# Longer gather-to-scatter lag, pieced accumulator initialisation, narrower output projection, and a reordered PE and ScalarE schedule

A Trainium2 kernel in raw Bass, reviewed for correctness before it was run.

## The reference

~~~python
import numpy as np
import jax
import jax.numpy as jnp
def _softmax(x, axis=-1):
    return jax.nn.softmax(x, axis=axis)
def _gelu(x):
    return jax.nn.gelu(x, approximate=True)
def _silu(x):
    return jax.nn.silu(x)
def _sigmoid(x):
    return jax.nn.sigmoid(x)
def _layernorm(x, axis=-1, eps=1e-05):
    m = jnp.mean(x, axis=axis, keepdims=True)
    v = jnp.var(x, axis=axis, keepdims=True)
    return (x - m) / jnp.sqrt(v + eps)
def _scatter_add(tgt, idx, src, axis=0):
    return tgt.at[idx].add(src)
def _segment_sum(src, seg, n):
    return jax.ops.segment_sum(src, seg, n)
kernel_name = 'mk_gnn_resnorm_d1_gnn_r32_950bf6'
def setup_inputs(seed: int=0):
    np.random.seed(seed)
    _w = jnp.asarray
    def _rec_inputs():
        import jax
        import jax.numpy as jnp
        _gk = jax.random.key(seed)
        x = -0.000202 + 1 * jax.random.normal(jax.random.fold_in(_gk, 1), (50000, 128), jnp.float32)
        src = jax.random.randint(jax.random.fold_in(_gk, 2), (50000,), 0, 50000, jnp.int32)
        dst = jnp.minimum((50000 * jax.random.uniform(jax.random.fold_in(_gk, 3), (50000,)) ** 2.0).astype(jnp.int32), 49999)
        _o = jnp.argsort(dst, stable=True)
        src = src[_o]
        dst = dst[_o]
        edge_attr_3 = -0.000451519 + 1.00018 * jax.random.normal(jax.random.fold_in(_gk, 12), (50000, 3), jnp.float32)
        edge_weight = jax.random.uniform(jax.random.fold_in(_gk, 13), (50000,), jnp.float32, 0.0, 0.999998)
        return (x, src, dst, edge_attr_3, edge_weight)
    x, src, dst, edge_attr_3, edge_weight = _rec_inputs()
    def _L0_gnn_setup():
        import jax, jax.numpy as jnp
        import numpy as np
        N = 50000
        E = 25000
        MUL = 32
        NB = 8
        R_MAX = 1.0
        AVG = 16.0
        SQ3 = 3.0 ** 0.5
        def _radial_embedding(r):
            x = jnp.clip(r / R_MAX, 0.0, 1.0)
            centers = jnp.arange(NB, dtype=jnp.float32) / (NB - 1)
            sigma = 1.0 / (NB - 1)
            emb = jnp.exp(-0.5 * ((x[:, None] - centers[None, :]) / sigma) ** 2)
            emb = emb * NB ** 0.5 * (r <= R_MAX).astype(jnp.float32)[:, None]
            return emb
        key = jax.random.key(seed)
        k = jax.random.split(key, 12)
        inp = {'node_feats': jax.random.normal(k[0], (N, 4 * MUL), dtype=jnp.float32), 'edge_vec': jax.random.normal(k[1], (E, 3), dtype=jnp.float32), 'edge_length': jax.random.uniform(k[2], (E,), dtype=jnp.float32), 'senders': jax.random.randint(k[3], (E,), 0, N, dtype=jnp.int32), 'receivers': jax.random.randint(k[4], (E,), 0, N, dtype=jnp.int32), 'num_nodes': N, 'W_up0': jax.random.normal(k[5], (MUL, MUL), dtype=jnp.float32), 'W_up1': jax.random.normal(k[6], (MUL, MUL), dtype=jnp.float32), 'mlp_w0': jax.random.normal(k[7], (NB, 64), dtype=jnp.float32) / NB ** 0.5, 'mlp_b0': jnp.zeros((64,), dtype=jnp.float32), 'mlp_w1': jax.random.normal(k[8], (64, 64), dtype=jnp.float32) / 8.0, 'mlp_b1': jnp.zeros((64,), dtype=jnp.float32), 'mlp_w2': jax.random.normal(k[9], (64, 4 * MUL), dtype=jnp.float32) / 8.0, 'mlp_b2': jnp.zeros((4 * MUL,), dtype=jnp.float32), 'W_out0': jax.random.normal(k[10], (2 * MUL, MUL), dtype=jnp.float32), 'W_out1': jax.random.normal(k[11], (2 * MUL, MUL), dtype=jnp.float32)}
        return inp
    _L0_gnn_all = _L0_gnn_setup()
    _L0_gnn_in = {k: v for k, v in _L0_gnn_all.items() if k in ('W_up0', 'W_up1', 'mlp_w0', 'mlp_b0', 'mlp_w1', 'mlp_b1', 'mlp_w2', 'mlp_b2', 'W_out0', 'W_out1')}
    del _L0_gnn_all
    return {'x': x, 'src': src, 'dst': dst, 'edge_attr_3': edge_attr_3, 'edge_weight': edge_weight, 'L0_gnn_W_up0': _L0_gnn_in['W_up0'], 'L0_gnn_W_up1': _L0_gnn_in['W_up1'], 'L0_gnn_mlp_w0': _L0_gnn_in['mlp_w0'], 'L0_gnn_mlp_b0': _L0_gnn_in['mlp_b0'], 'L0_gnn_mlp_w1': _L0_gnn_in['mlp_w1'], 'L0_gnn_mlp_b1': _L0_gnn_in['mlp_b1'], 'L0_gnn_mlp_w2': _L0_gnn_in['mlp_w2'], 'L0_gnn_mlp_b2': _L0_gnn_in['mlp_b2'], 'L0_gnn_W_out0': _L0_gnn_in['W_out0'], 'L0_gnn_W_out1': _L0_gnn_in['W_out1']}
def reference(x, src, dst, edge_attr_3, edge_weight, L0_gnn_W_up0, L0_gnn_W_up1, L0_gnn_mlp_w0, L0_gnn_mlp_b0, L0_gnn_mlp_w1, L0_gnn_mlp_b1, L0_gnn_mlp_w2, L0_gnn_mlp_b2, L0_gnn_W_out0, L0_gnn_W_out1):
    import jax
    import jax.numpy as jnp
    def _L0_gnn_ref(node_feats, edge_vec, edge_length, senders, receivers, num_nodes, W_up0, W_up1, mlp_w0, mlp_b0, mlp_w1, mlp_b1, mlp_w2, mlp_b2, W_out0, W_out1):
        import jax, jax.numpy as jnp
        import numpy as np
        N = 50000
        E = 25000
        MUL = 32
        NB = 8
        R_MAX = 1.0
        AVG = 16.0
        SQ3 = 3.0 ** 0.5
        def _radial_embedding(r):
            x = jnp.clip(r / R_MAX, 0.0, 1.0)
            centers = jnp.arange(NB, dtype=jnp.float32) / (NB - 1)
            sigma = 1.0 / (NB - 1)
            emb = jnp.exp(-0.5 * ((x[:, None] - centers[None, :]) / sigma) ** 2)
            emb = emb * NB ** 0.5 * (r <= R_MAX).astype(jnp.float32)[:, None]
            return emb
        f32 = jnp.float32
        rhat = edge_vec / (jnp.linalg.norm(edge_vec, axis=-1, keepdims=True) + 1e-12)
        Y1 = SQ3 * rhat
        emb = _radial_embedding(edge_length)
        h = jax.nn.silu(emb @ mlp_w0 + mlp_b0)
        h = jax.nn.silu(h @ mlp_w1 + mlp_b1)
        w = (h @ mlp_w2 + mlp_b2).reshape(-1, 4, MUL)
        s = node_feats[:, :MUL]
        v = node_feats[:, MUL:].reshape(-1, MUL, 3)
        xs = s @ W_up0 / f32(MUL) ** 0.5
        xv = jnp.einsum('nmc,mk->nkc', v, W_up1) / f32(MUL) ** 0.5
        ss = xs[senders]
        vv = xv[senders]
        m0 = w[:, 0] * ss
        m1 = w[:, 1][:, :, None] * ss[:, :, None] * Y1[:, None, :]
        m2 = w[:, 2][:, :, None] * vv
        m3 = w[:, 3] * (jnp.einsum('emc,ec->em', vv, Y1) / SQ3)
        mid_s = jnp.concatenate([m0, m3], axis=1)
        mid_v = jnp.concatenate([m1, m2], axis=1)
        msg_s = jax.ops.segment_sum(mid_s, receivers, num_segments=num_nodes)
        msg_v = jax.ops.segment_sum(mid_v, receivers, num_segments=num_nodes)
        out_s = msg_s @ W_out0 / f32(2 * MUL) ** 0.5
        out_v = jnp.einsum('nmc,mk->nkc', msg_v, W_out1) / f32(2 * MUL) ** 0.5
        out = jnp.concatenate([out_s, out_v.reshape(-1, 3 * MUL)], axis=1)
        return out / max(AVG, 1e-08)
    x = _layernorm(x + _L0_gnn_ref(x, edge_attr_3, edge_weight, src, dst, 50000, L0_gnn_W_up0, L0_gnn_W_up1, L0_gnn_mlp_w0, L0_gnn_mlp_b0, L0_gnn_mlp_w1, L0_gnn_mlp_b1, L0_gnn_mlp_w2, L0_gnn_mlp_b2, L0_gnn_W_out0, L0_gnn_W_out1), axis=-1)
    return x
_drawn_inputs = setup_inputs
def setup_inputs(seed=0):
    import zlib
    import numpy as np
    out = dict(_drawn_inputs(seed))
    spreads = {'L0_gnn_mlp_b0': (0.0, 0.8), 'L0_gnn_mlp_b1': (0.0, 0.8), 'L0_gnn_mlp_b2': (0.0, 0.8)}
    factors = {'edge_attr_3': 3.121,
     'edge_weight': 3.14,
     'L0_gnn_W_up0': 3.032,
     'L0_gnn_W_up1': 2.972,
     'L0_gnn_W_out0': 4.398}
    for name, (base, spread) in spreads.items():
        noise = np.random.default_rng([zlib.crc32(name.encode()), seed]).standard_normal(out[name].shape)
        drawn = base * np.exp(spread * noise) if base else spread * noise
        out[name] = jnp.asarray(drawn.astype(out[name].dtype))
    for name, factor in factors.items():
        out[name] = (out[name] * factor).astype(out[name].dtype)
    return out
~~~

## The kernel before

This version passed the check below.

~~~python
from contextlib import ExitStack
import concourse.bass as bass
from concourse import mybir
from concourse.alu_op_type import AluOpType as ALU
F32 = mybir.dt.float32
I32 = mybir.dt.int32
ACT = mybir.ActivationFunctionType
AX_X = mybir.AxisListType.X
P = 128
N = 50000
E = 50000
D = 128
MUL = 32
NB = 8
HID = 64
AVG = 16.0
EPS = 1e-5
PITCH = -(-E // P)
LAST = E - (P - 1) * PITCH
G = 4
UNITS = -(-PITCH // G)
UNITS += UNITS % 2
TILES = UNITS * G
LAG = 3
LONE = 9
MIDW = 9 * MUL
ROWS = 13
CHUNK = P * ROWS
CHUNKS = N // CHUNK
REST = N - CHUNKS * CHUNK
ZCOLS = 2500
assert (LONE + LAG) % 2 == 0 and UNITS > LONE + LAG
assert N * D % (P * ZCOLS) == 0 and CHUNKS % 2 == 0 and REST <= P
def bass_gnn(nc, x, src, dst, edge_vec, edge_len, W_up0, W_up1, w0, b0, w1, b1, w2, b2, W_out0, W_out1, out):
    acc = [nc.dram_tensor(f"acc{m}", (N + P, D), F32, kind="Internal").ap() for m in range(2)]
    ctx = ExitStack()
    with ctx:
        def sb(name, shape, dt=F32):
            return ctx.enter_context(nc.sbuf_tensor(name, shape, dt))
        def psum(name, shape):
            return ctx.enter_context(nc.psum_tensor(name, shape, F32))
        def sem(name):
            return ctx.enter_context(nc.semaphore(name))
        ident = sb("ident", [P, P])
        earlier = sb("earlier", [P, P])
        dump_row = sb("dump_row", [P, TILES], I32)
        dump_rowf = sb("dump_rowf", [P, G])
        zeros = sb("zeros", [P, ZCOLS])
        centers = sb("centers", [P, NB])
        up_raw = sb("up_raw", [P, D])
        up = sb("up", [P, D])
        mlp0 = sb("mlp0", [G * NB, 2, 2 * HID])
        mlp1 = sb("mlp1", [2 * HID, 2 * HID])
        mlp2 = sb("mlp2", [2 * HID, 2, D])
        bias0 = sb("bias0", [2 * HID, 1])
        bias1 = sb("bias1", [2 * HID, 1])
        bias2 = sb("bias2", [P, D])
        out_raw = sb("out_raw", [P, 2, D])
        outw = sb("outw", [P, 2, D])
        src_all = sb("src_all", [P, TILES], I32)
        dst_int = sb("dst_int", [P, TILES], I32)
        dst_all = sb("dst_all", [P, TILES])
        index = sb("index", [P, UNITS + LAG, 2, G], I32)
        vec_all = sb("vec_all", [P, TILES, 3])
        vec_sq = sb("vec_sq", [P, TILES, 3])
        norm = sb("norm", [P, TILES])
        len_all = sb("len_all", [P, TILES])
        len_clip = sb("len_clip", [P, TILES])
        basis_all = sb("basis_all", [P, TILES, NB])
        index_now = sb("index_now", [P, 2, 2, G], I32)
        sender = sb("sender", [P, 2, G, D])
        basis = sb("basis", [P, 2, G * NB])
        dst_now = sb("dst_now", [P, 2, G])
        basisT = sb("basisT", [G * NB, 2, P])
        senderT = sb("senderT", [P, 2, G * P])
        hid0 = sb("hid0", [2 * HID, 2, 2 * P])
        hid1 = sb("hid1", [2 * HID, 2, 2 * P])
        same = sb("same", [P, 2, G, P])
        junk = sb("junk", [P, 2, G, P])
        count = sb("count", [P, 2, G])
        rowf = sb("rowf", [P, 2, G])
        wts = sb("wts", [P, 2, G, D])
        mid = sb("mid", [P, 2, G, MIDW])
        proj = sb("proj", [P, 2, G, 3 * MUL])
        dot = sb("dot", [P, 2, G, MUL])
        sumT = sb("sumT", [P, 2, G, 2, P])
        msg = sb("msg", [P, 2, G, D])
        part0 = sb("part0", [P, 2, ROWS, D])
        part1 = sb("part1", [P, 2, ROWS, D])
        total = sb("total", [P, 2, ROWS, D])
        normed = sb("normed", [P, 2, ROWS, D])
        stats = sb("stats", [P, 2, ROWS, 6])
        mean = sb("mean", [P, 2, ROWS])
        half_gap = sb("half_gap", [P, 2, ROWS])
        gap_sq = sb("gap_sq", [P, 2, ROWS])
        var = sb("var", [P, 2, ROWS])
        std = sb("std", [P, 2, ROWS])
        rstd = sb("rstd", [P, 2, ROWS])
        shift = sb("shift", [P, 2, ROWS])
        eps = sb("eps", [P, 1])
        ps_hid = psum("ps_hid", [P, 4, P])
        ps_sT = psum("ps_sT", [P, G * P])
        ps_up = psum("ps_up", [P, G, D])
        ps_wts = psum("ps_wts", [P, G, D])
        ps_dst = psum("ps_dst", [P, G, P])
        ps_sum = [psum(f"ps_sum{r}", [P, 2, 2, P]) for r in range(2)]
        ps_msg = psum("ps_msg", [P, G, D])
        cleared = sem("cleared")
        consts = sem("consts")
        loaded = sem("loaded")
        edges_in = sem("edges_in")
        acc_init = [sem(f"acc_init{m}") for m in range(2)]
        dve_pre = sem("dve_pre")
        act_pre = sem("act_pre")
        prepared = sem("prepared")
        weights = sem("weights")
        zeroed = sem("zeroed")
        index_in = sem("index_in")
        pool_staged = sem("pool_staged")
        pool_passed = sem("pool_passed")
        gathered = [sem(f"gathered{b}") for b in range(2)]
        basis_staged = sem("basis_staged")
        basisT_ps = sem("basisT_ps")
        senderT_ps = sem("senderT_ps")
        dst_ps = sem("dst_ps")
        basisT_ready = sem("basisT_ready")
        senderT_ready = sem("senderT_ready")
        hid0_ps = sem("hid0_ps")
        hid0_ready = sem("hid0_ready")
        hid1_ps = sem("hid1_ps")
        hid1_ready = sem("hid1_ready")
        up_ps = sem("up_ps")
        wts_ps = sem("wts_ps")
        same_ready = sem("same_ready")
        rows_ready = sem("rows_ready")
        dve_step = sem("dve_step")
        dve_step_dot = sem("dve_step_dot")
        wts_ready = sem("wts_ready")
        mid_ready = sem("mid_ready")
        sum_ps = [sem(f"sum_ps{r}") for r in range(2)]
        sum_ready = [sem(f"sum_ready{r}") for r in range(2)]
        msg_ps = sem("msg_ps")
        msg_ready = sem("msg_ready")
        scattered = [[sem(f"scattered{b}_{i}") for i in range(G)] for b in range(2)]
        parts_in = [sem(f"parts_in{b}") for b in range(2)]
        total_ready = sem("total_ready")
        stat_step = sem("stat_step")
        var_ready = sem("var_ready")
        std_ready = sem("std_ready")
        shift_ready = sem("shift_ready")
        normed_ready = sem("normed_ready")
        stored = [sem(f"stored{b}") for b in range(2)]
        block = ctx.enter_context(nc.Block())
        WEIGHT_DMAS = 1 + 3 + G + 2 + 2 + 4 + 1 + 4
        ACC_DMAS = [2, 1 + N * D // (P * ZCOLS)]
        SPANS = [(0, 112), (112, 15)]
        def column(v):
            return v.rearrange("(k a) -> k a", a=1)
        def wide(a, axis, n):
            a = a.unsqueeze(axis)
            shape = list(a.shape)
            shape[axis] = n
            return a.broadcast_to(shape)
        @block.sync
        def _(sp):
            sp.wait_ge(zeroed, 1)
            for m in range(2):
                sp.dma_start(acc[m][N:N + P, :], zeros[:, 0:D]).then_inc(acc_init[m], 16)
            for k in range(N * D // (P * ZCOLS)):
                rows = acc[1][0:N, :].rearrange("n d -> (n d)")[k * P * ZCOLS:(k + 1) * P * ZCOLS]
                sp.dma_start(rows.rearrange("(p f) -> p f", p=P), zeros[:, :]).then_inc(acc_init[1], 16)
            sp.dma_start(acc[0][0:N, :].rearrange("n d -> (n d)").rearrange("(p f) -> p f", p=P),
                         x.rearrange("n d -> (n d)").rearrange("(p f) -> p f", p=P)).then_inc(acc_init[0], 16)
            for i in range(2, G):
                for b in range(2):
                    sp.wait_ge(scattered[b][i], 8 * UNITS)
            def load(c, b, first):
                if not first:
                    sp.wait_ge(total_ready, c - 1)
                for part, a in ((part0, acc[0]), (part1, acc[1])):
                    sp.dma_start(part[:, b, :, :].rearrange("p r d -> p (r d)"),
                                 a[bass.ds(c * CHUNK, CHUNK), :].rearrange("(p r) d -> p (r d)", p=P)
                                 ).then_inc(parts_in[b], 16)
            def store(c, b):
                sp.wait_ge(normed_ready, c + 1)
                sp.dma_start(out[bass.ds(c * CHUNK, CHUNK), :].rearrange("(p r) d -> p (r d)", p=P),
                             normed[:, b, :, :].rearrange("p r d -> p (r d)")).then_inc(stored[b], 16)
            load(0, 0, True)
            load(1, 1, True)
            with sp.Fori(0, CHUNKS // 2 - 1) as i:
                for b in range(2):
                    load(2 * i + 2 + b, b, False)
                    store(2 * i + b, b)
            sp.wait_ge(total_ready, CHUNKS - 1)
            for part, a in ((part0, acc[0]), (part1, acc[1])):
                sp.dma_start(part[0:REST, 0, 0, :], a[CHUNKS * CHUNK:N, :]).then_inc(parts_in[0], 16)
            for b in range(2):
                store(CHUNKS - 2 + b, b)
            sp.wait_ge(normed_ready, CHUNKS + 1)
            sp.dma_start(out[CHUNKS * CHUNK:N, :], normed[0:REST, 0, 0, :]).then_inc(stored[0], 16)
            sp.wait_ge(stored[0], 16 * (CHUNKS // 2 + 1))
            sp.wait_ge(stored[1], 16 * (CHUNKS // 2))
        @block.gpsimd
        def _(pool):
            pool.memset(src_all[:, :], 0).then_inc(cleared, 1)
            pool.iota(dump_row[:, :], [[0, TILES]], base=N, channel_multiplier=1).then_inc(cleared, 1)
            pool.memset(len_all[:, :], 0.0).then_inc(cleared, 1)
            pool.memset(vec_all[:, :, :], 0.0).then_inc(cleared, 1)
            pool.wait_ge(cleared, 4)
            pool.tensor_copy(dst_int[:, :], dump_row[:, :]).then_inc(cleared, 1)
            for a in (up_raw[:, :], mlp0[:, :, :], mlp1[:, :], mlp2[:, :, :]):
                pool.memset(a, 0.0)
            pool.memset(out_raw[:, :, :], 0.0).then_inc(consts, 1)
            for k in range(NB):
                pool.memset(centers[:, k:k + 1], k / (NB - 1))
            pool.memset(ident[:, :], 0.0)
            pool.memset(eps[:, :], EPS)
            pool.memset(earlier[:, :], 1.0).then_inc(consts, 1)
            pool.wait_ge(consts, 2)
            pool.affine_select(out=ident[:, :], in_=ident[:, :], compare_op=ALU.not_equal, fill=1.0,
                               base=0, pattern=[[-1, P]], channel_multiplier=1).then_inc(consts, 1)
            pool.affine_select(out=earlier[:, :], in_=earlier[:, :], compare_op=ALU.is_gt, fill=0.0,
                               base=0, pattern=[[-1, P]], channel_multiplier=1).then_inc(consts, 1)
            def stage(s, b, gathers=True, scatters=True, reused=True):
                if reused:
                    pool.wait_ge(gathered[b], 8 * G * ((min(s, UNITS) if isinstance(s, int) else s) - b))
                if scatters:
                    pool.wait_ge(rows_ready, s - LAG + 1)
                first, last = (0 if gathers else 1), (2 if scatters else 1)
                pool.tensor_copy(index_now[:, b, first:last, :], index[:, bass.ds(s, 1), first:last, :]
                                 .rearrange("p s a i -> p (s a) i")).then_inc(pool_staged, 1)
            def step(s, b, gathers=True, scatters=True, reused=True, lone=False, begins=False, following=None):
                v, c = s - LAG, 1 - b
                pool.wait_ge(pool_staged, s + 1)
                if gathers and reused:
                    pool.wait_ge(senderT_ps, s - 1)
                if scatters:
                    pool.wait_ge(msg_ready, v + 1)
                pool.sem_inc(pool_passed, 1)
                for i in range(G):
                    if gathers:
                        pool.indirect_dma_start(sender[:, b, i, :], None, x,
                                                bass.IndirectOffsetOnAxis(ap=index_now[:, b, 0, i:i + 1], axis=0)
                                                ).then_inc(gathered[b], 16)
                    if scatters:
                        back = 1 if lone else 2
                        if i >= back:
                            pool.wait_ge(scattered[c][i - back], 8 * (v - c) + 16)
                            pool.sem_inc(pool_passed, 1)
                        elif not begins:
                            pool.wait_ge(scattered[b][G + i - back], 8 * (v - c) + 16 * c)
                            pool.sem_inc(pool_passed, 1)
                        m = 1 if lone else i % 2
                        pool.indirect_dma_start(acc[m], bass.IndirectOffsetOnAxis(ap=index_now[:, b, 1, i:i + 1],
                                                                                  axis=0),
                                                msg[:, c, i, :], None, compute_op=ALU.add
                                                ).then_inc(scattered[c][i], 16)
                    if i == 1 and following is not None:
                        stage(s + 1, 1 - b, **following)
            pool.wait_ge(index_in, 1)
            stage(0, 0, scatters=False, reused=False)
            for s in range(LAG):
                step(s, s % 2, scatters=False, reused=s >= 2,
                     following=dict(scatters=s + 1 >= LAG, reused=s + 1 >= 2))
            pool.wait_ge(acc_init[1], 16 * ACC_DMAS[1])
            step(LAG, LAG % 2, lone=True, begins=True, following={})
            with pool.Fori(2, (LONE + LAG) // 2) as j:
                for b in range(2):
                    step(2 * j + b, b, lone=True, following={})
            pool.wait_ge(acc_init[0], 16 * ACC_DMAS[0])
            with pool.Fori((LONE + LAG) // 2, UNITS // 2 - 1) as j:
                for b in range(2):
                    step(2 * j + b, b, following={})
            for s in range(UNITS - 2, UNITS + LAG):
                step(s, s % 2, gathers=s < UNITS,
                     following=dict(gathers=s + 1 < UNITS) if s + 1 < UNITS + LAG else None)
            def add(c, k, rows=ROWS, parts=P):
                b = k % 2
                pool.wait_ge(parts_in[b], c * 16 + 32 - 16 * b)
                if k >= 2:
                    pool.wait_ge(normed_ready, c - 1)
                pool.tensor_tensor(total[0:parts, b, 0:rows, :], part0[0:parts, b, 0:rows, :],
                                   part1[0:parts, b, 0:rows, :], ALU.add).then_inc(total_ready, 1)
            for c in range(2):
                add(c, c)
            with pool.Fori(1, CHUNKS // 2) as j:
                for k in range(2):
                    add(2 * j + k, 2 + k)
            add(CHUNKS, CHUNKS, 1, REST)
        @block.tensor
        def _(pe):
            pe.wait_ge(consts, 4)
            pe.wait_ge(weights, 5)
            pe.wait_ge(loaded, 16 * WEIGHT_DMAS)
            def turn(u, k):
                b = k % 2
                pe.wait_ge(basis_staged, u + 1)
                if k >= 1:
                    pe.wait_ge(hid1_ready, u)
                pe.transpose(ps_hid[0:G * NB, 2, :], basis[:, b, :], ident[:, :]).then_inc(basisT_ps, 1)
                if k >= 1:
                    pe.wait_ge(same_ready, u)
                for i in range(G):
                    mm = pe.transpose(ps_dst[:, i, :], dst_now[:, b, i:i + 1].broadcast_to([P, P]), ident[:, :])
                mm.then_inc(dst_ps, 1)
                pe.wait_ge(gathered[b], u * (16 * G // 2) + 16 * G - 16 * G * b // 2)
                if k >= 1:
                    pe.wait_ge(senderT_ready, u)
                for i in range(G):
                    mm = pe.transpose(ps_sT[:, P * i:P * (i + 1)], sender[:, b, i, :], ident[:, :])
                mm.then_inc(senderT_ps, 1)
            def hidden0(u, k):
                b = k % 2
                pe.wait_ge(basisT_ready, u + 1)
                for q in range(2):
                    mm = pe.matmul(ps_hid[:, q, :], mlp0[:, q, :], basisT[:, b, :], start=True, stop=True)
                mm.then_inc(hid0_ps, 1)
            def hidden1(u, k):
                pe.wait_ge(hid0_ready, u + 1)
                pe.matmul(ps_hid[:, 2:4, :], mlp1[:, :], hid0[:, k % 2, :], start=True, stop=True
                          ).then_inc(hid1_ps, 1)
            def project_up(u, k):
                b = k % 2
                pe.wait_ge(senderT_ready, u + 1)
                if k >= 1:
                    pe.wait_ge(mid_ready, u)
                for i in range(G):
                    mm = pe.matmul(ps_up[:, i, :], senderT[:, b, P * i:P * (i + 1)], up[:, :], start=True, stop=True)
                mm.then_inc(up_ps, 1)
            def radial(u, k):
                b = k % 2
                pe.wait_ge(hid1_ready, u + 1)
                for i in range(G):
                    mm = pe.matmul(ps_wts[:, i, :], hid1[:, b, P * (i // 2):P * (i // 2 + 1)], mlp2[:, i % 2, :],
                                   start=True, stop=True)
                mm.then_inc(wts_ps, 1)
            def sums(v, k, r):
                b = k % 2
                if r == 0:
                    pe.wait_ge(mid_ready, v + 1)
                if k >= 1:
                    pe.wait_ge(sum_ready[r], v)
                for i in range(2):
                    for h in range(2):
                        mm = pe.matmul(ps_sum[r][:, i, h, :], mid[:, b, 2 * r + i, P * h:P * (h + 1)],
                                       same[:, b, 2 * r + i, :], start=True, stop=True)
                mm.then_inc(sum_ps[r], 1)
            def project_out(v, k):
                b = k % 2
                if k >= 1:
                    pe.wait_ge(msg_ready, v)
                for i in range(G):
                    if i % 2 == 0:
                        pe.wait_ge(sum_ready[i // 2], v + 1)
                    for h in range(2):
                        mm = pe.matmul(ps_msg[:, i, :], sumT[:, b, i, h, :], outw[:, h, :],
                                       start=(h == 0), stop=(h == 1))
                mm.then_inc(msg_ps, 1)
            def unit(u, k, tail=False):
                if not tail:
                    turn(u, k)
                    hidden0(u, k)
                if k >= 1:
                    sums(u - 1, k - 1, 0)
                if not tail:
                    hidden1(u, k)
                if k >= 1:
                    sums(u - 1, k - 1, 1)
                    project_out(u - 1, k - 1)
                if not tail:
                    project_up(u, k)
                    radial(u, k)
            for u in range(2):
                unit(u, u)
            with pe.Fori(1, UNITS // 2) as j:
                for k in range(2):
                    unit(2 * j + k, 4 + k)
            unit(UNITS, UNITS, tail=True)
        @block.scalar
        def _(act):
            act.wait_ge(cleared, 5)
            for a, v, w in ((src_all, src, 1), (dst_int, dst, 1), (len_all, edge_len, 1), (vec_all, edge_vec, 3)):
                flat = v if w == 1 else v.rearrange("e c -> (e c)")
                to = a if w == 1 else a[:, :, :].rearrange("p t c -> p (t c)")
                for p0, n in SPANS:
                    act.dma_start(to[p0:p0 + n, 0:PITCH * w],
                                 flat[p0 * PITCH * w:(p0 + n) * PITCH * w].rearrange("(p t) -> p t", p=n)
                                 ).then_inc(edges_in, 16)
                act.dma_start(to[P - 1:P, 0:LAST * w],
                             flat[(P - 1) * PITCH * w:E * w].rearrange("(p t) -> p t", p=1)).then_inc(edges_in, 16)
            act.wait_ge(consts, 1)
            act.dma_start(up_raw[0:MUL, 0:MUL], W_up0).then_inc(loaded, 16)
            for c in range(3):
                rows = up_raw[MUL + c:MUL + c + 3 * (MUL - 1) + 1:3, MUL * (c + 1):MUL * (c + 2)]
                act.dma_start(rows, W_up1).then_inc(loaded, 16)
            for i in range(G):
                act.dma_start(mlp0[NB * i:NB * (i + 1), i // 2, HID * (i % 2):HID * (i % 2 + 1)], w0
                             ).then_inc(loaded, 16)
            for s in range(2):
                half = slice(HID * s, HID * (s + 1))
                act.dma_start(mlp1[half, half], w1).then_inc(loaded, 16)
                act.dma_start(mlp2[half, s, :], w2).then_inc(loaded, 16)
                act.dma_start(bias0[half, :], column(b0)).then_inc(loaded, 16)
                act.dma_start(bias1[half, :], column(b1)).then_inc(loaded, 16)
            act.dma_start(bias2[:, :], b2.partition_broadcast(P)).then_inc(loaded, 16)
            for h in range(2):
                for k in range(2):
                    w = W_out0 if h == 0 and k == 0 else W_out1
                    act.dma_start(out_raw[2 * MUL * k:2 * MUL * (k + 1), h, MUL * (2 * h + k):MUL * (2 * h + k + 1)], w
                                 ).then_inc(loaded, 16)
            act.wait_ge(dve_pre, 1)
            act.activation(norm[:, :], norm[:, :], ACT.Sqrt).then_inc(act_pre, 1)
            act.wait_ge(dve_pre, 4)
            act.activation(basis_all[:, :, :], basis_all[:, :, :], ACT.Square, scale=float(NB - 1)
                           ).then_inc(act_pre, 1)
            act.wait_ge(act_pre, 2)
            act.activation(basis_all[:, :, :], basis_all[:, :, :], ACT.Exp, scale=-0.5).then_inc(act_pre, 1)
            act.wait_ge(loaded, 16 * WEIGHT_DMAS)
            act.mul(up[:, :], up_raw[:, :], MUL ** -0.5).then_inc(weights, 1)
            by = 1.0 / (AVG * (2 * MUL) ** 0.5)
            for k in range(4):
                for h in range(2):
                    rows = slice(MUL * k, MUL * (k + 1))
                    y = 3 ** 0.5 if k == 2 or (k == 0 and h == 1) else 1.0
                    mm = act.mul(outw[rows, h, :], out_raw[rows, h, :], by * y)
                mm.then_inc(weights, 1)
            def stage(u, k):
                b = k % 2
                act.copy(basis[:, b, :].rearrange("p (i k) -> p i k", k=NB), basis_all[:, bass.ds(u * G, G), :])
                act.copy(dst_now[:, b, :], dst_all[:, bass.ds(u * G, G)]).then_inc(basis_staged, 1)
            def sums_out(v, k, r):
                b = k % 2
                act.wait_ge(sum_ps[r], v + 1)
                act.copy(sumT[:, b, 2 * r:2 * r + 2, :, :], ps_sum[r][:, :, :, :]).then_inc(sum_ready[r], 1)
            def msg_out(v, k):
                b = k % 2
                act.wait_ge(msg_ps, v + 1)
                if k >= 2:
                    for i in range(2, G):
                        act.wait_ge(scattered[b][i], 8 * (v - b))
                act.copy(msg[:, b, :, 0:MUL], ps_msg[:, :, 0:MUL])
                act.copy(msg[:, b, :, MUL:D].rearrange("p i (k c) -> p i c k", c=3),
                         ps_msg[:, :, MUL:D].rearrange("p i (c k) -> p i c k", c=3)).then_inc(msg_ready, 1)
            def unit(u, k, tail=False, last=False):
                b = k % 2
                if not tail:
                    act.wait_ge(basisT_ps, u + 1)
                    act.copy(basisT[:, b, :], ps_hid[0:G * NB, 2, :]).then_inc(basisT_ready, 1)
                    act.wait_ge(senderT_ps, u + 1)
                    act.copy(senderT[:, b, :], ps_sT[:, :]).then_inc(senderT_ready, 1)
                    if not last:
                        stage(u + 2, k)
                    act.wait_ge(hid0_ps, u + 1)
                    act.activation(hid0[:, b, :], ps_hid[:, 0:2, :].rearrange("p q e -> p (q e)"), ACT.Silu,
                                   bias=bias0[:, :]).then_inc(hid0_ready, 1)
                if k >= 1:
                    sums_out(u - 1, k - 1, 0)
                if not tail:
                    act.wait_ge(hid1_ps, u + 1)
                    act.activation(hid1[:, b, :], ps_hid[:, 2:4, :].rearrange("p q e -> p (q e)"), ACT.Silu,
                                   bias=bias1[:, :]).then_inc(hid1_ready, 1)
                if k >= 1:
                    sums_out(u - 1, k - 1, 1)
                    msg_out(u - 1, k - 1)
            act.wait_ge(prepared, 3)
            stage(0, 0)
            stage(1, 1)
            for u in range(2):
                unit(u, u)
            with act.Fori(1, UNITS // 2 - 1) as j:
                for k in range(2):
                    unit(2 * j + k, 4 + k)
            for u in range(UNITS - 2, UNITS):
                unit(u, u, last=True)
            unit(UNITS, UNITS, tail=True)
            def normalise(c, k, rows=ROWS, parts=P):
                b = k % 2
                act.wait_ge(var_ready, c + 1)
                act.activation(std[0:parts, b, 0:rows], var[0:parts, b, 0:rows], ACT.Sqrt, bias=eps[0:parts, :]
                               ).then_inc(std_ready, 1)
                act.wait_ge(shift_ready, c + 1)
                if k >= 2:
                    act.wait_ge(stored[b], c * 8 - 8 * b)
                for r in range(rows):
                    mm = act.activation(normed[0:parts, b, r, :], total[0:parts, b, r, :], ACT.Identity,
                                        scale=rstd[0:parts, b, r:r + 1], bias=shift[0:parts, b, r:r + 1])
                mm.then_inc(normed_ready, 1)
            for c in range(2):
                normalise(c, c)
            with act.Fori(1, CHUNKS // 2) as j:
                for k in range(2):
                    normalise(2 * j + k, 2 + k)
            normalise(CHUNKS, CHUNKS, 1, REST)
        @block.vector
        def _(dve):
            dve.memset(zeros[:, :], 0.0).then_inc(zeroed, 1)
            dve.wait_ge(edges_in, 16 * 12)
            dve.tensor_copy(index[:, 0:UNITS, 0, :], src_all[:, :].rearrange("p (s i) -> p s i", i=G)
                            ).then_inc(index_in, 1)
            dve.wait_ge(consts, 4)
            dve.tensor_tensor(vec_sq[:, :, :], vec_all[:, :, :], vec_all[:, :, :], ALU.mult).then_inc(prepared, 1)
            dve.wait_ge(prepared, 1)
            dve.tensor_reduce(norm[:, :], vec_sq[:, :, :], AX_X, ALU.add).then_inc(dve_pre, 1)
            dve.tensor_copy(dump_rowf[:, :], dump_row[:, 0:G]).then_inc(dve_pre, 1)
            dve.tensor_scalar(len_clip[:, :], len_all[:, :], 0.0, 1.0, ALU.max, ALU.min).then_inc(dve_pre, 1)
            dve.wait_ge(dve_pre, 3)
            dve.tensor_tensor(basis_all[:, :, :], wide(len_clip[:, :], 2, NB), wide(centers[:, :], 1, TILES),
                              ALU.subtract).then_inc(dve_pre, 1)
            dve.tensor_scalar(len_all[:, :], len_all[:, :], 1.0, NB ** 0.5, ALU.is_le, ALU.mult).then_inc(dve_pre, 1)
            dve.tensor_copy(dst_all[:, :], dst_int[:, :]).then_inc(prepared, 1)
            dve.wait_ge(act_pre, 1)
            dve.tensor_scalar(norm[:, :], norm[:, :], 1e-12, None, ALU.add).then_inc(dve_pre, 1)
            dve.wait_ge(dve_pre, 6)
            dve.reciprocal(norm[:, :], norm[:, :]).then_inc(dve_pre, 1)
            dve.wait_ge(dve_pre, 7)
            dve.tensor_tensor(vec_all[:, :, :], vec_all[:, :, :], wide(norm[:, :], 2, 3), ALU.mult
                              ).then_inc(dve_pre, 1)
            dve.wait_ge(act_pre, 3)
            dve.tensor_tensor(basis_all[:, :, :], basis_all[:, :, :], wide(len_all[:, :], 2, NB), ALU.mult
                              ).then_inc(prepared, 1)
            dve.wait_ge(dve_pre, 8)
            dve.wait_ge(loaded, 16 * WEIGHT_DMAS)
            def equal_receivers(u, k):
                b = k % 2
                dst_col = dst_all[:, bass.ds(u * G, G)]
                dve.wait_ge(dst_ps, u + 1)
                if k >= 2:
                    dve.wait_ge(sum_ps[1], u - 1)
                dve.tensor_tensor(same[:, b, :, :], ps_dst[:, :, :], wide(dst_col, 2, P), ALU.is_equal
                                  ).then_inc(same_ready, 1)
                dve.wait_ge(same_ready, u + 1)
                for i in range(G):
                    mm = dve.tensor_tensor_reduce(junk[:, b, i, :], same[:, b, i, :], earlier[:, :], 1.0, 0.0,
                                                  ALU.mult, ALU.add, count[:, b, i:i + 1])
                mm.then_inc(dve_step, 1)
                dve.tensor_tensor(rowf[:, b, :], dump_rowf[:, :], dst_col, ALU.subtract).then_inc(dve_step, 1)
                dve.wait_ge(dve_step, 5 * u + 2)
                dve.scalar_tensor_tensor(out=rowf[:, b, :], in0=count[:, b, :], scalar=1.0, in1=rowf[:, b, :],
                                         op0=ALU.min, op1=ALU.mult).then_inc(dve_step, 1)
                dve.wait_ge(dve_step, 5 * u + 3)
                dve.tensor_tensor(index[:, bass.ds(u + LAG, 1), 1, :].rearrange("p s i -> p (s i)"), rowf[:, b, :],
                                  dst_col, ALU.add).then_inc(rows_ready, 1)
            def products(u, k):
                b = k % 2
                y = vec_all[:, bass.ds(u * G, G), :]
                w, md = wts[:, b, :, :], mid[:, b, :, :]
                s, v = ps_up[:, :, 0:MUL], ps_up[:, :, MUL:D].rearrange("p i (c k) -> p i c k", c=3)
                pairs = md[:, :, 0:8 * MUL].rearrange("p i (c k) -> p i c k", c=4)
                pj = proj[:, b, :, :].rearrange("p i (c k) -> p i c k", c=3)
                dve.wait_ge(wts_ps, u + 1)
                dve.tensor_tensor(w, ps_wts[:, :, :], wide(bias2[:, :], 1, G), ALU.add).then_inc(wts_ready, 1)
                dve.wait_ge(up_ps, u + 1)
                dve.tensor_tensor(pj, v, wide(y, 3, MUL), ALU.mult).then_inc(dve_step, 1)
                dve.wait_ge(wts_ready, u + 1)
                dve.tensor_tensor(md[:, :, 0:MUL], w[:, :, 0:MUL], s, ALU.mult)
                dve.tensor_tensor(md[:, :, 8 * MUL:9 * MUL], w[:, :, MUL:2 * MUL], s, ALU.mult
                                  ).then_inc(dve_step, 1)
                dve.tensor_tensor(pairs[:, :, 1:4, MUL:2 * MUL], v, wide(w[:, :, 2 * MUL:3 * MUL], 2, 3), ALU.mult)
                dve.wait_ge(dve_step, 5 * u + 5)
                dve.tensor_reduce(dot[:, b, :, :], pj.rearrange("p i c k -> p i k c"), AX_X, ALU.add
                                  ).then_inc(dve_step_dot, 1)
                dve.tensor_tensor(pairs[:, :, 1:4, 0:MUL], wide(md[:, :, 8 * MUL:9 * MUL], 2, 3), wide(y, 3, MUL),
                                  ALU.mult)
                dve.wait_ge(dve_step_dot, u + 1)
                dve.tensor_tensor(md[:, :, MUL:2 * MUL], w[:, :, 3 * MUL:D], dot[:, b, :, :], ALU.mult
                                  ).then_inc(mid_ready, 1)
            def unit(u, k):
                equal_receivers(u, k)
                products(u, k)
            for u in range(2):
                unit(u, u)
            with dve.Fori(1, UNITS // 2) as j:
                for k in range(2):
                    unit(2 * j + k, 4 + k)
            def statistics(c, k, rows=ROWS, parts=P):
                b = k % 2
                dve.wait_ge(total_ready, c + 1)
                for r in range(rows):
                    mm = dve.bn_stats(stats[0:parts, b, r, :], total[0:parts, b, r, :])
                mm.then_inc(stat_step, 1)
                st = stats[0:parts, b, 0:rows, :]
                mn, hg, gs = (a[0:parts, b, 0:rows] for a in (mean, half_gap, gap_sq))
                vr, sd, rs, sh = (a[0:parts, b, 0:rows] for a in (var, std, rstd, shift))
                dve.wait_ge(stat_step, 5 * c + 1)
                dve.tensor_tensor(mn, st[:, :, 1], st[:, :, 4], ALU.add)
                dve.tensor_tensor(vr, st[:, :, 2], st[:, :, 5], ALU.add)
                dve.tensor_tensor(hg, st[:, :, 1], st[:, :, 4], ALU.subtract).then_inc(stat_step, 1)
                dve.wait_ge(stat_step, 5 * c + 2)
                dve.tensor_scalar(mn, mn, 0.5, None, ALU.mult)
                dve.scalar_tensor_tensor(out=gs, in0=hg, scalar=0.25, in1=hg, op0=ALU.mult, op1=ALU.mult
                                         ).then_inc(stat_step, 1)
                dve.wait_ge(stat_step, 5 * c + 3)
                dve.scalar_tensor_tensor(out=vr, in0=vr, scalar=1.0 / D, in1=gs, op0=ALU.mult, op1=ALU.add
                                         ).then_inc(var_ready, 1)
                dve.wait_ge(std_ready, c + 1)
                if k >= 2:
                    dve.wait_ge(normed_ready, c - 1)
                dve.reciprocal(rs, sd).then_inc(stat_step, 1)
                dve.wait_ge(stat_step, 5 * c + 4)
                dve.scalar_tensor_tensor(out=sh, in0=mn, scalar=-1.0, in1=rs, op0=ALU.mult, op1=ALU.mult
                                         ).then_inc(shift_ready, 1)
                dve.nop().then_inc(stat_step, 1)
            for c in range(2):
                statistics(c, c)
            with dve.Fori(1, CHUNKS // 2) as j:
                for k in range(2):
                    statistics(2 * j + k, 2 + k)
            statistics(CHUNKS, CHUNKS, 1, REST)
_INS = ['x', 'src', 'dst', 'edge_attr_3', 'edge_weight', 'L0_gnn_W_up0', 'L0_gnn_W_up1', 'L0_gnn_mlp_w0',
        'L0_gnn_mlp_b0', 'L0_gnn_mlp_w1', 'L0_gnn_mlp_b1', 'L0_gnn_mlp_w2', 'L0_gnn_mlp_b2', 'L0_gnn_W_out0',
        'L0_gnn_W_out1']
def kernel(**inputs):
    import numpy as _np
    import concourse.bacc as _bacc
    from concourse import mybir as _mybir
    from concourse.bass_utils import run_bass_kernel_spmd as _run
    nc = _bacc.Bacc("TRN2", target_bir_lowering=False, num_devices=1)
    arrays, args = {}, []
    for name in _INS:
        a = _np.ascontiguousarray(inputs[name])
        arrays[f"in_{name}_dram"] = a
        args.append(nc.dram_tensor(f"in_{name}_dram", a.shape, _mybir.dt.from_np(a.dtype), kind="ExternalInput").ap())
    args.append(nc.dram_tensor("out_0_dram", (N, D), F32, kind="ExternalOutput").ap())
    bass_gnn(nc, *args)
    r = _run(nc, [arrays], core_ids=[0])
    return r.results[0]["out_0_dram"]
~~~

## The change

The change gives the pipeline one more unit between a gather and the scatter that follows from it, raising `LAG` to 4 and `LONE` to 10. It initialises both accumulators in 20 pieces each, with at most two of each accumulator's pieces in flight, so the edge traffic is not queued behind one huge DMA. The output projection becomes two independent 64-column matmuls per tile instead of an accumulating pair over a zero-padded weight. On PE and ScalarE the MLP and up-projection of the new unit move ahead of the previous unit's segment sums to shorten waits.

~~~diff
--- before.py
+++ after.py
@@ -20,18 +20,19 @@
 G = 4
 UNITS = -(-PITCH // G)
 UNITS += UNITS % 2
 TILES = UNITS * G
-LAG = 3
-LONE = 9
+LAG = 4
+LONE = 10
 MIDW = 9 * MUL
 ROWS = 13
 CHUNK = P * ROWS
 CHUNKS = N // CHUNK
 REST = N - CHUNKS * CHUNK
 ZCOLS = 2500
+PIECES = N * D // (P * ZCOLS)
 assert (LONE + LAG) % 2 == 0 and UNITS > LONE + LAG
-assert N * D % (P * ZCOLS) == 0 and CHUNKS % 2 == 0 and REST <= P
+assert N * D % (P * ZCOLS) == 0 and PIECES % 2 == 0 and CHUNKS % 2 == 0 and REST <= P
 def bass_gnn(nc, x, src, dst, edge_vec, edge_len, W_up0, W_up1, w0, b0, w1, b1, w2, b2, W_out0, W_out1, out):
     acc = [nc.dram_tensor(f"acc{m}", (N + P, D), F32, kind="Internal").ap() for m in range(2)]
     ctx = ExitStack()
     with ctx:
@@ -54,10 +55,10 @@
         mlp2 = sb("mlp2", [2 * HID, 2, D])
         bias0 = sb("bias0", [2 * HID, 1])
         bias1 = sb("bias1", [2 * HID, 1])
         bias2 = sb("bias2", [P, D])
-        out_raw = sb("out_raw", [P, 2, D])
-        outw = sb("outw", [P, 2, D])
+        out_raw = sb("out_raw", [P, 2, 2 * MUL])
+        outw = sb("outw", [P, 2, 2 * MUL])
         src_all = sb("src_all", [P, TILES], I32)
         dst_int = sb("dst_int", [P, TILES], I32)
         dst_all = sb("dst_all", [P, TILES])
         index = sb("index", [P, UNITS + LAG, 2, G], I32)
@@ -108,9 +109,10 @@
         cleared = sem("cleared")
         consts = sem("consts")
         loaded = sem("loaded")
         edges_in = sem("edges_in")
-        acc_init = [sem(f"acc_init{m}") for m in range(2)]
+        acc_init = [[sem(f"acc_init{m}_{k}") for k in range(2)] for m in range(2)]
+        spare_rows = sem("spare_rows")
         dve_pre = sem("dve_pre")
         act_pre = sem("act_pre")
         prepared = sem("prepared")
         weights = sem("weights")
@@ -151,9 +153,8 @@
         normed_ready = sem("normed_ready")
         stored = [sem(f"stored{b}") for b in range(2)]
         block = ctx.enter_context(nc.Block())
         WEIGHT_DMAS = 1 + 3 + G + 2 + 2 + 4 + 1 + 4
-        ACC_DMAS = [2, 1 + N * D // (P * ZCOLS)]
         SPANS = [(0, 112), (112, 15)]
         def column(v):
             return v.rearrange("(k a) -> k a", a=1)
         def wide(a, axis, n):
@@ -164,14 +165,19 @@
         @block.sync
         def _(sp):
             sp.wait_ge(zeroed, 1)
             for m in range(2):
-                sp.dma_start(acc[m][N:N + P, :], zeros[:, 0:D]).then_inc(acc_init[m], 16)
-            for k in range(N * D // (P * ZCOLS)):
-                rows = acc[1][0:N, :].rearrange("n d -> (n d)")[k * P * ZCOLS:(k + 1) * P * ZCOLS]
-                sp.dma_start(rows.rearrange("(p f) -> p f", p=P), zeros[:, :]).then_inc(acc_init[1], 16)
-            sp.dma_start(acc[0][0:N, :].rearrange("n d -> (n d)").rearrange("(p f) -> p f", p=P),
-                         x.rearrange("n d -> (n d)").rearrange("(p f) -> p f", p=P)).then_inc(acc_init[0], 16)
+                sp.dma_start(acc[m][N:N + P, :], zeros[:, 0:D]).then_inc(spare_rows, 16)
+            for m in (1, 0):
+                whole = acc[m][0:N, :].rearrange("n d -> (n d)")
+                for k in range(PIECES):
+                    piece = slice(k * P * ZCOLS, (k + 1) * P * ZCOLS)
+                    source = zeros[:, :] if m == 1 else x.rearrange("n d -> (n d)")[piece].rearrange(
+                        "(p f) -> p f", p=P)
+                    if k >= 2:
+                        sp.wait_ge(acc_init[m][k % 2], 16 * (k // 2))
+                    sp.dma_start(whole[piece].rearrange("(p f) -> p f", p=P), source
+                                 ).then_inc(acc_init[m][k % 2], 16)
             for i in range(2, G):
                 for b in range(2):
                     sp.wait_ge(scattered[b][i], 8 * UNITS)
             def load(c, b, first):
@@ -229,9 +235,9 @@
                 first, last = (0 if gathers else 1), (2 if scatters else 1)
                 pool.tensor_copy(index_now[:, b, first:last, :], index[:, bass.ds(s, 1), first:last, :]
                                  .rearrange("p s a i -> p (s a) i")).then_inc(pool_staged, 1)
             def step(s, b, gathers=True, scatters=True, reused=True, lone=False, begins=False, following=None):
-                v, c = s - LAG, 1 - b
+                v, c = s - LAG, (b + LAG) % 2
                 pool.wait_ge(pool_staged, s + 1)
                 if gathers and reused:
                     pool.wait_ge(senderT_ps, s - 1)
                 if scatters:
@@ -247,9 +253,9 @@
                         if i >= back:
                             pool.wait_ge(scattered[c][i - back], 8 * (v - c) + 16)
                             pool.sem_inc(pool_passed, 1)
                         elif not begins:
-                            pool.wait_ge(scattered[b][G + i - back], 8 * (v - c) + 16 * c)
+                            pool.wait_ge(scattered[1 - c][G + i - back], 8 * (v - c) + 16 * c)
                             pool.sem_inc(pool_passed, 1)
                         m = 1 if lone else i % 2
                         pool.indirect_dma_start(acc[m], bass.IndirectOffsetOnAxis(ap=index_now[:, b, 1, i:i + 1],
                                                                                   axis=0),
@@ -261,14 +267,17 @@
             stage(0, 0, scatters=False, reused=False)
             for s in range(LAG):
                 step(s, s % 2, scatters=False, reused=s >= 2,
                      following=dict(scatters=s + 1 >= LAG, reused=s + 1 >= 2))
-            pool.wait_ge(acc_init[1], 16 * ACC_DMAS[1])
+            for k in range(2):
+                pool.wait_ge(acc_init[1][k], 16 * PIECES // 2)
+            pool.wait_ge(spare_rows, 32)
             step(LAG, LAG % 2, lone=True, begins=True, following={})
             with pool.Fori(2, (LONE + LAG) // 2) as j:
                 for b in range(2):
                     step(2 * j + b, b, lone=True, following={})
-            pool.wait_ge(acc_init[0], 16 * ACC_DMAS[0])
+            for k in range(2):
+                pool.wait_ge(acc_init[0][k], 16 * PIECES // 2)
             with pool.Fori((LONE + LAG) // 2, UNITS // 2 - 1) as j:
                 for b in range(2):
                     step(2 * j + b, b, following={})
             for s in range(UNITS - 2, UNITS + LAG):
@@ -352,25 +361,24 @@
                 for i in range(G):
                     if i % 2 == 0:
                         pe.wait_ge(sum_ready[i // 2], v + 1)
                     for h in range(2):
-                        mm = pe.matmul(ps_msg[:, i, :], sumT[:, b, i, h, :], outw[:, h, :],
-                                       start=(h == 0), stop=(h == 1))
+                        mm = pe.matmul(ps_msg[:, i, 2 * MUL * h:2 * MUL * (h + 1)], sumT[:, b, i, h, :],
+                                       outw[:, h, :], start=True, stop=True)
                 mm.then_inc(msg_ps, 1)
             def unit(u, k, tail=False):
                 if not tail:
                     turn(u, k)
                     hidden0(u, k)
+                    project_up(u, k)
+                    hidden1(u, k)
                 if k >= 1:
                     sums(u - 1, k - 1, 0)
                 if not tail:
-                    hidden1(u, k)
+                    radial(u, k)
                 if k >= 1:
                     sums(u - 1, k - 1, 1)
                     project_out(u - 1, k - 1)
-                if not tail:
-                    project_up(u, k)
-                    radial(u, k)
             for u in range(2):
                 unit(u, u)
             with pe.Fori(1, UNITS // 2) as j:
                 for k in range(2):
@@ -405,9 +413,9 @@
             act.dma_start(bias2[:, :], b2.partition_broadcast(P)).then_inc(loaded, 16)
             for h in range(2):
                 for k in range(2):
                     w = W_out0 if h == 0 and k == 0 else W_out1
-                    act.dma_start(out_raw[2 * MUL * k:2 * MUL * (k + 1), h, MUL * (2 * h + k):MUL * (2 * h + k + 1)], w
+                    act.dma_start(out_raw[2 * MUL * k:2 * MUL * (k + 1), h, MUL * k:MUL * (k + 1)], w
                                  ).then_inc(loaded, 16)
             act.wait_ge(dve_pre, 1)
             act.activation(norm[:, :], norm[:, :], ACT.Sqrt).then_inc(act_pre, 1)
             act.wait_ge(dve_pre, 4)
@@ -452,15 +460,14 @@
                         stage(u + 2, k)
                     act.wait_ge(hid0_ps, u + 1)
                     act.activation(hid0[:, b, :], ps_hid[:, 0:2, :].rearrange("p q e -> p (q e)"), ACT.Silu,
                                    bias=bias0[:, :]).then_inc(hid0_ready, 1)
-                if k >= 1:
-                    sums_out(u - 1, k - 1, 0)
                 if not tail:
                     act.wait_ge(hid1_ps, u + 1)
                     act.activation(hid1[:, b, :], ps_hid[:, 2:4, :].rearrange("p q e -> p (q e)"), ACT.Silu,
                                    bias=bias1[:, :]).then_inc(hid1_ready, 1)
                 if k >= 1:
+                    sums_out(u - 1, k - 1, 0)
                     sums_out(u - 1, k - 1, 1)
                     msg_out(u - 1, k - 1)
             act.wait_ge(prepared, 3)
             stage(0, 0)
~~~

## The check

The check is the build for the chip, then a run in the instruction-level simulator with its race detector on. The run must end, and the outputs must be finite and agree with the reference within bounds. The ways it can end:

A. it passes
B. a data race: two accesses to the same memory (SBUF, PSUM or DRAM) that nothing orders, a PSUM bank conflict among them
C. a semaphore race: a wait that different increments can meet, or an increment or clear that is not ordered with a wait and can change what the wait sees
D. deadlock or hang: instructions wait on each other for ever, whether the build finds the cycle, the simulator stops, or the run times out
E. NaN or inf turns up in an output or on the way
F. wrong values: finite, but they differ from the reference by more than the check allows
G. a read of memory that was never written or still holds another tile's data, or an access out of bounds
H. the build refuses the kernel: no space, an operand or instruction that the hardware rules do not allow, or a check of the builder such as low-precision accumulation
I. the chip stops the program with an error

## The review, before the run

Constants: PITCH = 391, UNITS = 98, TILES = 392, PIECES = 20, CHUNKS = 30, REST = 80. All asserts hold.

**Pool trip ranges (least trust).** The prologue `for s in range(LAG)` now runs steps 0 to 3. Then `step(LAG, LAG % 2, lone=True, begins=True, following={})` runs s = 4. The next loop is still `with pool.Fori(2, (LONE + LAG) // 2) as j`, whose first trip is `step(2 * j + b, b, ...)` with j = 2, b = 0, so s = 4 again. With LAG = 3 the lone first step was 3 and the loop continued at 4. With LAG = 4 the loop would have to start after step 5, so step 4 is executed twice.

What orders the second step 4 against the first:
- `pool_staged >= 5`, `senderT_ps >= 3` and `msg_ready >= 1` were all met already, so none of them holds it back.
- It gathers into `sender[:, 0, i, :]` again. Pool has not waited on `gathered[0]` since the first step 4, because `stage(5, 1)` waits only on `gathered[1]`. For i = 3 the two gathers are unordered writes to the same bytes.
- PE `turn(4)` waits `gathered[0] >= 4*32 + 64 = 192`. The first step 4 supplies exactly that, so PE transposes `sender[:, 0]` while the repeated gather may be writing it.
- The repeated scatter i = 0 has `begins=False`, v = 0, c = 0. It waits `scattered[1][3] >= 0`, which is no wait. The first step's scatter i = 3 into `acc[1]` is not known complete, so two accumulating DMAs overlap on one tensor. Both can hit the shared dump rows N + p. The Trainium skill, "DMA: Bandwidth & Descriptors", says that nothing protects bytes between an accumulate's read and its write.
- Unit 0's messages are added twice, so the values would also be wrong.

Lasting effects:
- `gathered[0]` stays 64 ahead, one whole even unit.
- `scattered[0][i]` stays 16 ahead.
- `pool_staged` stays 1 ahead, because `stage(5, 1)` runs twice.
- Later even-unit waits therefore pass one buffer use early: PE reads of `sender`, reuse of `index_now`, and reuse of `msg` in `msg_out`.
- `gathered[0] >= 192` and `scattered[0][3] >= 16` can be met by either copy's completion, so a semaphore race is also present. The memory conflict starts at the first repeated gather.
- Every extra increment makes waits easier, so no hang follows.

**Checked and found safe:**
- Parity: c = (b + 4) % 2 = b = v % 2. The previous-step wait `scattered[1 - c][G + i - back]` at `8 * (v - c) + 16 * c` is right for both parities when each step runs once.
- Initialisation: each `acc_init[m][k]` gets 10 × 16 = 160 and is awaited at 160. `spare_rows` gets 32 and is awaited at 32. The throttle waits name exactly what was issued.
- Output projection: h = 0 holds W_out0 and W_out1 in columns 0–63, and h = 1 holds W_out1 twice. Written to `ps_msg[:, i, 64h:64h+64]`, this reproduces the old four column groups. Nothing accumulates, so `start=True` on every matmul in that bank is harmless.
- PE order: `project_up` waits `mid_ready >= u`, which also frees `ps_wts` for the earlier `radial`. `hidden1` follows `hid0_ready`. The next `turn` waits `hid1_ready`.
- ScalarE order: `hid1` no longer sits behind `sums_out`. PE issues `hidden1(u)` before `sums(u-1, 0)`, so there is no cycle.
- `sumT`, `hid1`, `senderT`, `same` and `mid` keep two buffers with the earlier reader ordered.
- `index` is sized UNITS + LAG, so writes at u + 4 fit.
- Deadlock over the longer lag: step s scatters unit s − 4, whose message needs PE unit s − 3 and gather s − 3, already issued.
- Layernorm and its counts are untouched.

Chances: A 1%, B 73%, C 13%, D 2%, E 1%, F 7%, G 1%, H 1%, I 1%.

Forecast: B

## The result

The version failed with a data race.

~~~text
RaceCondition: Single-core race (core 0)
WRITE(sender) without proper synchronization with prior op READ(sender) which is PE instruction #134, but this WRITE is only synchronized with PE instructions through #65. The current op is SDMA packets on SWDGE queue 0 (qPoolDynamic) engines 0,1,2,3,4,5,6,7,8,9,10,11,12,13,14,15 (#24 on engine 0).
Prior Instruction I-892 :  PE Matmult wait:S[senderT_ready]>=R[PE_tmp_874] out=[dt.float32@ps_sT_set:[[512, 128], [1, 128]]] in=[dt.float32@ident_set:[[128, 128], [1, 128]], dt.float32@sender_set:[[1024, 128], [1, 128]]] start_tensor_calc=True stop_tensor_calc=True is_transpose=True tile_size=(128, 128) tile_position=(0, 0) 
Current Instruction I-355 :  PL DMACopy out=[dt.float32@sender_set:[[1024, 128], [1, 128]]] in=[dt.float32@in_x_dram_set:[[128, 50000], [1, 128]], dt.int32@index_now_set:[[16, 128], [1, 1]], R[Pool_last_index_353]] queue=qPoolDynamic mode=Copy oob_is_err=True cce_op=AluOpType.bypass single_packet=False ant_dge_precooked=False  update:S[gathered0]+=16
~~~

## The repair

A later version passed the same check. Against the failing version:

~~~diff
--- before.py
+++ after.py
@@ -30,7 +30,7 @@
 REST = N - CHUNKS * CHUNK
 ZCOLS = 2500
 PIECES = N * D // (P * ZCOLS)
-assert (LONE + LAG) % 2 == 0 and UNITS > LONE + LAG
+assert LONE % 2 == 0 and LAG % 2 == 0 and UNITS > LONE + LAG
 assert N * D % (P * ZCOLS) == 0 and PIECES % 2 == 0 and CHUNKS % 2 == 0 and REST <= P
 def bass_gnn(nc, x, src, dst, edge_vec, edge_len, W_up0, W_up1, w0, b0, w1, b1, w2, b2, W_out0, W_out1, out):
     acc = [nc.dram_tensor(f"acc{m}", (N + P, D), F32, kind="Internal").ap() for m in range(2)]
@@ -271,8 +271,9 @@
             for k in range(2):
                 pool.wait_ge(acc_init[1][k], 16 * PIECES // 2)
             pool.wait_ge(spare_rows, 32)
-            step(LAG, LAG % 2, lone=True, begins=True, following={})
-            with pool.Fori(2, (LONE + LAG) // 2) as j:
+            step(LAG, 0, lone=True, begins=True, following={})
+            step(LAG + 1, 1, lone=True, following={})
+            with pool.Fori(LAG // 2 + 1, (LONE + LAG) // 2) as j:
                 for b in range(2):
                     step(2 * j + b, b, lone=True, following={})
             for k in range(2):
~~~

## Which parts matter

Each of these was run through the same check:

- only the part of the repair at lines 33 to 33 (from `assert (LONE + LAG) % 2 == 0 and UNITS > LONE + LAG`) of the failing version: failed with a data race, as before
- only the part of the repair at lines 274 to 275 (from `step(LAG, LAG % 2, lone=True, begins=True, following={})`) of the failing version: passed the check

## Why

The fault is a step that Pool executes twice. The change set `LAG = 4` but left the loop start as the literal 2. The code runs `step(LAG, LAG % 2, lone=True, begins=True, following={})`, which is s = 4, and then `with pool.Fori(2, (LONE + LAG) // 2) as j`. The first trip of that loop calls `step(2 * j + b, b, lone=True, following={})` with j = 2 and b = 0, so s = 4 again. With `LAG = 3` the single step was 3 and the loop correctly continued at 4.

**How the message arises, counted out.** Step 4 gathers into `sender[:, 0, i, :]`. Its guard against PE's latest earlier read of that slot is `pool.wait_ge(senderT_ps, s - 1)`, which is 3. That covers the PE reads of unit 2, the previous user of buffer 0.

- PE issues 20 matmuls and transposes in unit 0 (9 in `turn`, 2 + 4 + 1 + 4 after it). It issues 36 in each later unit, with 8 for the sums and 8 for the output projection.
- Counting from one, units 0 and 1 end at #56. Unit 2's `turn` is #57 to #65, and #65 raises `senderT_ps` to 3. This is the message's "only synchronized with PE instructions through #65".
- Units 2 and 3 end at #128. In unit 4, #129 is the basis transpose and #130 to #133 are the receiver transposes. #134 is the first sender transpose, the one behind the `senderT_ready` wait that the message prints.
- On Pool's queue, steps 0 to 3 issue 16 gathers, and the first step 4 issues 4 gathers and 4 scatters, 24 in all. If packets are numbered from zero with one per DMA and engine, #24 is gather i = 0 of the repeated step 4.

The first step 4 brings `gathered[0]` to 192, which is the threshold of `turn(4)`, so PE reads unit 4's senders. The repeated gather writes the same slot. The repeated step's wait for 3 on `senderT_ps` was already met, and ordering that write after unit 4's read would need 5.

**What the repair does.** The two schedule lines are the cure. `step(LAG + 1, 1, lone=True, following={})` completes the pair, and `pool.Fori(LAG // 2 + 1, ...)` starts at 3. Steps 4 and 5 then run singly and the loop covers 6 to 13, each step once. This part alone passed.

It removes the second gather and the second scatter, so it does more than silence the check. In the failing version `msg[:, 0]` would be scattered to unit 0's rows a second time, and `gathered[0]` would stay 64 ahead (not run to that point).

The new assert changes nothing in the built program, since `LONE = 10` and `LAG = 4` satisfy both forms. Alone it failed as before. It records the even `LAG` that the new parities 0 and 1 and the new loop start rely on.

The initialisation pieces, the 64-column projection and the PE and ScalarE reordering are untouched by the repair and pass with it.

The run stopped at the first race. It does not show whether the overlapping accumulates, the two gathers against each other, or the semaphore values would have been reported next.

## On a chip

Yes, by the code, though no chip run is shown: the repeated step scatters `msg[:, 0]` into `acc[1]` at unit 0's rows a second time, with unit 0's messages or, since `msg_out(2)` may refill the buffer once the first copy's scatters are counted, possibly unit 2's, and it leaves `gathered[0]` at 256, which already meets `turn(6)`'s wait, so PE may transpose unit 4's senders as unit 6's. The reported pair itself should rewrite the same rows, because `index_now[:, 0]` is not restaged between the two copies. The Trainium skill, "DMA: Bandwidth & Descriptors", adds that overlapping accumulates on the same bytes can lose additions.

## The review in hindsight

The review was right. The deciding step was putting numbers into the trip ranges: "whose first trip is `step(2 * j + b, b, ...)` with j = 2, b = 0, so s = 4 again" is the substance of its first paragraph. It then checked the waits at the head of the repeated step against values already reached, including `senderT_ps >= 3`, and placed the first conflict "at the first repeated gather". The PE counts in the message agree with that.

A small flaw is one of emphasis. It listed the two gathers against each other first, while the tool named the repeated gather against PE's read of unit 4. The review did name that pair in its next bullet, but it did not spell out that `senderT_ps >= 3` covers PE's reads of the buffer only up to unit 2. Its "Unit 0's messages are added twice" also leaves out that ScalarE may have refilled `msg[:, 0]` with unit 2's messages by then. The wrong values it also foresaw were not reached by the run.

## What to carry to other kernels

When a pipeline depth constant changes, write out the step numbers of the prologue, each loop and the epilogue, and check that every step occurs exactly once; literal loop bounds that encode the old depth are the first suspects. An assert on the sum of two constants can still hold while the start of a paired loop is wrong, so check the start as well as the end. Where semaphores are only counted up and waited on with `wait_ge`, a repeated step passes its own waits, because their thresholds were already met the first time, so it can show up as a race on the buffer it refills.
